# A change to a kernel

A Trainium2 kernel in raw Bass. Each change is traced through the code before it is run; then its result is given, and at the end why.

## The inputs

From the reference program:

~~~python
kernel_name = 'mk_xattn_ffn_d1_seqx_r4_7ac368'
~~~

The reference program's inputs, by name, type and shape:

~~~text
x: float32 [16, 256, 256]
ctx_1024: float32 [16, 256, 256]
mask_1x1xSxS2_ik0: int32 [1, 1, 256, 256]
L0_xattn_Wq_w: float32 [256, 256]
L0_xattn_Wq_b: float32 [256]
L0_xattn_Wk_w: float32 [256, 256]
L0_xattn_Wk_b: float32 [256]
L0_xattn_Wv_w: float32 [256, 256]
L0_xattn_Wv_b: float32 [256]
L0_xattn_Wo_w: float32 [256, 256]
L0_xattn_Wo_b: float32 [256]
L0_ffn_gate_w: float32 [8, 256]
L0_ffn_experts_gate_up: float32 [8, 704, 256]
L0_ffn_experts_down: float32 [8, 256, 352]
L0_ffn_shared_gate_w: float32 [704, 256]
L0_ffn_shared_up_w: float32 [704, 256]
L0_ffn_shared_down_w: float32 [256, 704]
L0_ffn_shared_expert_gate_w: float32 [1, 256]
~~~

## The kernel

This version passes the check below. Parts that the changes do not touch are left out, as marked.

~~~python
import concourse.bass as bass
from concourse import mybir
from contextlib import ExitStack
FP32 = mybir.dt.float32
FP16 = mybir.dt.float16
BF16 = mybir.dt.bfloat16
INT32 = mybir.dt.int32
UINT32 = mybir.dt.uint32
ALU = mybir.AluOpType
ACT = mybir.ActivationFunctionType
AX = mybir.AxisListType
P = 128
D = 256
NB = 16
SEQ = 256
TOK = NB * SEQ
NT = TOK // P
TT = SEQ // P
DC = D // P
H = 16
DK = D // H
NP = H // 2
HG = 4
NE = 8
INTER = 352
NX = NE + 2
IC = [128, 128, 96]
FW = 2 * DC * INTER + len(IC) * D
UP0 = DC * INTER
DOWN0 = 2 * DC * INTER
ROWS = 48
EPS = 1e-5
MASKED = 2.0 ** 30
SCALE = DK ** -0.5
BLK = 512
NBLK = TOK // BLK
BT = BLK // P
TOPK = 2
NTILE = TOPK * TOK // P + NE - 1
TERMS = ((0, 0), (1, 0), (0, 1))
def block_kernel(nc, x, ctx, mask, w_in, bias_in, w_o, ffn_in, gate_in, ident_in, consts_in, out, qk_scratch, m_scratch,
                 den_scratch, hrow_dram, hT_dram, sw_dram, sorted_rows, sorted_out):
    with ExitStack() as life:
        sb = lambda stack, n, s, t: stack.enter_context(nc.sbuf_tensor(n, s, t))
        sem = lambda n: life.enter_context(nc.semaphore(n))
# ... lines 46 to 58 left out
def attention(nc, sb, sem, xr, fwh, fwl, ident, identh, sel, chosen, wsel, wshared, x, ctx, mask, w_in, bias_in, w_o,
              ffn_in, gate_in, ident_in, qk_scratch, m_scratch, den_scratch, hrow_dram, hT_dram, sw_dram, sorted_rows):
    NG = NE + 1
    with ExitStack() as here:
        t = lambda n, s, d: sb(here, n, s, d)
        pt = lambda n, s: here.enter_context(nc.psum_tensor(n, s, FP32))
        WA = 3 * DC * D + HG * D
        STAGE = FW // 2
# ... lines 67 to 108 left out
        hn = xn
        hrow = t("hrow", [P, TT, 2 * D], FP16)
        hT = t("hT", [P, 2, DC, SEQ], FP16)
        g32 = t("g32", [P, DC, NG], FP32)
        gh = t("gh", [P, DC, NG], FP16)
        gl = t("gl", [P, DC, NG], FP16)
        lg = t("lg", [P, TT, NG], FP32)
        ex = t("ex", [P, TT, NG], FP32)
        top = t("top", [P, TT], FP32)
        tot = t("tot", [P, TT], FP32)
        cmp_ = t("cmp", [P, TT, NE, NE], FP32)
        rank = t("rank", [P, TT, NE], FP32)
        zeros = t("zeros", [P, D], FP16)
        ps_st = [pt(f"ps_st{i}", [P, 4 * SEQ]) for i in range(2)]
        ps_o = pt("ps_o", [P, HG * SEQ])
        ps_m = [pt(f"ps_m{i}", [P, 2 * SEQ]) for i in range(2)]
        WQ, WK, WV, WO = 0, DC * D, 2 * DC * D, 3 * DC * D
        s_x = [sem(f"s_x{i}") for i in range(8)]
        s_c = sem("s_c")
        s_aw = sem("s_aw"); s_bias = sem("s_bias"); s_mi = sem("s_mi"); s_id = sem("s_id")
        s_fw = sem("s_fw"); s_sw = sem("s_sw"); s_fwd = sem("s_fwd"); s_wo = sem("s_wo")
        s_awh = sem("s_awh"); s_awl = sem("s_awl")
        s_const = sem("s_const"); s_ones = sem("s_ones"); s_wv = sem("s_wv")
        s_bh = sem("s_bh"); s_bl = sem("s_bl")
        s_idb = sem("s_idb")
        s_nz = sem("s_nz"); s_mbf = sem("s_mbf"); s_mbq = sem("s_mbq"); s_mbT = sem("s_mbT"); s_mbk = sem("s_mbk")
        s_anyb = sem("s_anyb"); s_any33 = sem("s_any33")
        s_stat = sem("s_stat"); s_pow = sem("s_pow"); s_xn = sem("s_xn")
        s_xt = sem("s_xt"); s_ct = sem("s_ct")
        s_xh = sem("s_xh"); s_xl = sem("s_xl"); s_ch = sem("s_ch"); s_cl = sem("s_cl")
        s_q = sem("s_q"); s_k = sem("s_k"); s_v = sem("s_v")
        s_qh = sem("s_qh"); s_ql = sem("s_ql"); s_kh = sem("s_kh"); s_kl = sem("s_kl"); s_vx = sem("s_vx")
        s_qw = sem("s_qw"); s_kw = sem("s_kw")
        s_qk = [sem(f"s_qk{i}") for i in range(3)]
        s_s = sem("s_s"); s_mx = sem("s_mx"); s_mt = sem("s_mt"); s_nm = sem("s_nm"); s_mw = sem("s_mw")
        s_mr = [sem(f"s_mr{i}") for i in range(3)]
        s_st = sem("s_st"); s_e = sem("s_e"); s_pv = sem("s_pv")
        s_oc = sem("s_oc"); s_dw = sem("s_dw"); s_dr = sem("s_dr"); s_rc = sem("s_rc"); s_rw = sem("s_rw"); s_rr = sem("s_rr")
        s_n = sem("s_n"); s_onh = sem("s_onh"); s_onl = sem("s_onl")
        s_o = sem("s_o"); s_res = sem("s_res")
        s_free = [sem(f"s_free{i}") for i in range(2)]
        s_dch = sem("s_dch"); s_pch = sem("s_pch"); s_ach = sem("s_ach")
        s_g = sem("s_g"); s_gh = sem("s_gh"); s_gl = sem("s_gl"); s_idh = sem("s_idh"); s_zero = sem("s_zero"); s_zs = sem("s_zs")
        s_st2 = sem("s_st2"); s_pow2 = sem("s_pow2"); s_hn = sem("s_hn"); s_rh = sem("s_rh"); s_rl = sem("s_rl")
        s_hw = sem("s_hw"); s_ht = sem("s_ht"); s_th = sem("s_th"); s_tw = sem("s_tw"); s_rt = sem("s_rt")
        s_sub = sem("s_sub"); s_ex = sem("s_ex"); s_route = sem("s_route")
        order = ["mask", "any"]
        slots = {0: ("mt", "rt"), 1: ("xt",), 2: ("ct",), 3: ("q",), 4: ("k",), 5: ("v",), 6: ("ht",), 7: ("o",)}
        lag = {"mt": 2, "xt": 0, "ct": 0, "q": 0, "k": 0, "v": 0, "o": 4, "ht": 5, "rt": 6}
        ITER = NB + 7
        LAG_S, LAG_T, LAG_V = 8, 20, 21
        def uses(i, u):
            return [(kind, i - lag[kind]) for kind in slots[u] if 0 <= i - lag[kind] < NB]
        for i in range(ITER):
            for u in range(8):
                order += uses(i, u)
        use = {k: n for n, k in enumerate(order)}
        bank = lambda k: ps_m[use[k] % 2]
        def wait_bank(eng, k):
            if use[k] // 2:
                eng.wait_ge(s_free[use[k] % 2], use[k] // 2)
        def units(i, u):
            g = 8 * i + u
            found = []
            for late in (LAG_S, LAG_T, LAG_V):
                found.append(divmod(g - late, 8) if 0 <= g - late < 8 * NB else None)
            return found
        pair, before = {}, {}
        held = [None, None]
        for i in range(ITER):
            for u in range(8):
                s, st, _ = units(i, u)
                for kind, unit, alone, own in (("S", s, 8 * i + u < LAG_T, 0), ("T", st, 8 * i + u >= 8 * NB + LAG_S, 1)):
                    if unit:
                        k = (kind, 8 * unit[0] + unit[1])
                        pair[k] = k[1] % 2 if alone else own
                        before[k] = held[pair[k]]
                        held[pair[k]] = k
        def wait_pair(eng, k):
            if before[k]:
                eng.wait_ge(s_mx if before[k][0] == "S" else s_e, before[k][1] + 1)
        halves = [(e, part) for e in [NE, NE + 1, *range(NE)] for part in range(2)]
        EXTRA = len(halves) - NB
        due, j = {}, 0
        for i in range(1, NB + 1):
            due[i] = [[j], [j + 1] if 5 <= i < 5 + EXTRA else []]
            j += len(due[i][0]) + len(due[i][1])
        place = lambda e: e if e < NE else e - TOPK
        def dividing(i, u):
            g = 8 * i + u - LAG_V - 7
            return [(b, g - 8 * b) for b in range(max(0, g // 8 - 1), min(NB, g // 8 + 1)) if 0 <= g - 8 * b <= 6]
        free = lambda k: s_free[use[k] % 2]
        block = here.enter_context(nc.Block())
        @block.sync
        def _(eng):
            xv = x.rearrange("(n p) d -> p n d", p=P)
            cv = ctx.rearrange("(b t p) d -> b p t d", p=P, t=TT)
            def load_c(b):
                if b:
                    eng.wait_ge(s_ct, b)
                eng.dma_start(c32[:, :, :], cv[b, :, :, :]).then_inc(s_c, 16)
            eng.dma_start(xr[:, 0:4, :], xv[:, 0:4, :]).then_inc(s_x[0], 16)
            eng.dma_start(mi[:, :, :], mask.rearrange("(t p) k -> p t k", p=P)).then_inc(s_mi, 16)
            eng.dma_start(ident[:, :], ident_in).then_inc(s_id, 16)
            eng.dma_start(aw32[:, 0:WV], w_in[:, 0:WV]).then_inc(s_aw, 16)
            load_c(0)
            eng.dma_start(b32[0:1, :], bias_in).then_inc(s_bias, 16)
            eng.dma_start(b32[32:33, :], bias_in).then_inc(s_bias, 16)
            eng.dma_start(wv32[:, :], w_in[:, WV:WO]).then_inc(s_wv, 16)
            eng.dma_start(g32[:, :, :], gate_in.rearrange("(c p) e -> p c e", p=P)).then_inc(s_g, 16)
            for n in range(1, 8):
                eng.dma_start(xr[:, 4 * n:4 * n + 4, :], xv[:, 4 * n:4 * n + 4, :]).then_inc(s_x[n], 16)
            eng.wait_ge(s_awl, 1)
            eng.dma_start(aw32[:, 0:HG * D], w_o).then_inc(s_wo, 16)
            def load_half(j):
                eng.wait_ge(s_awl, 3 + j)
                if j and halves[j - 1][0] >= NE:
                    e, part = halves[j - 1]
                    cols = slice(part * STAGE, (part + 1) * STAGE)
                    for n, w in enumerate((fwh, fwl)):
                        eng.dma_start(sw_dram[e - NE, n, :, cols], w[:, place(e), cols]).then_inc(s_sw, 16)
                e, part = halves[j]
                eng.dma_start(aw32[:, :], ffn_in[e, :, part * STAGE:(part + 1) * STAGE]).then_inc(s_fw, 16)
            for i in range(ITER):
                for j in due.get(i, ((), ()))[0]:
                    load_half(j)
                if 0 < i <= 2 * NE:
                    if i == 1:
                        eng.wait_ge(s_zero, 1)
                    first, last = ((i - 1) * NTILE) // (2 * NE), (i * NTILE) // (2 * NE)
                    eng.dma_start(sorted_rows[first * P:last * P, :].rearrange("(p n) (l w) -> p (n l) w", p=P, l=2),
                                  zeros[:, :].unsqueeze(1).broadcast_to([P, 2 * (last - first), D])).then_inc(s_zs, 16)
                b = i - 2
                if 0 <= b < NB:
                    eng.wait_ge(s_nm, b + 1)
                    eng.dma_start(m_scratch[b, :, :], nm[:, :]).then_inc(s_mw, 16)
                    eng.wait_ge(s_mw, 16 * (b + 1))
                    mv_ = m_scratch[b, :, :].rearrange("(h p) t -> h p t", h=2)
                    for hh in range(2):
                        eng.dma_start(qs[b % 3][64 * hh + ROWS:64 * hh + ROWS + 1, :, :],
                                      mv_[hh:hh + 1, :, :]).then_inc(s_mr[b % 3], 16)
                if i < NB:
                    if i + 1 < NB:
                        load_c(i + 1)
                    for what, hl, s_lo, s_w in ((0, qhl, s_ql, s_qw), (1, khl, s_kl, s_kw)):
                        eng.wait_ge(s_lo, i + 1)
                        eng.dma_start(qk_scratch[i, what, :, :, :, :].rearrange("l h r t -> r l h t"),
                                      hl[:, :, :, :]).then_inc(s_w, 16)
                    if i == 0:
                        eng.wait_ge(s_const, 8)
                    if i >= 3:
                        eng.wait_ge(s_st, 8 * (i - 2))
                    for what, dst, s_w, parts in ((0, qs[i % 3], s_qw, (0, 0, 1)), (1, ks[i % 3], s_kw, (0, 1, 0))):
                        eng.wait_ge(s_w, 16 * (i + 1))
                        for hh in range(2):
                            for n, part in enumerate(parts):
                                row = 64 * hh + 16 * n
                                src = qk_scratch[i, what, part, hh, :, :].rearrange("(p d) t -> d p t", d=DK)
                                eng.dma_start(dst[row:row + DK, :, :], src).then_inc(s_qk[i % 3], 16)
                for j in due.get(i, ((), ()))[1]:
                    load_half(j)
        @block.gpsimd
        def _(eng):
            chain = [0]
            def link(ins):
                chain[0] += 1
                ins.then_inc(s_pch, 1)
                eng.wait_ge(s_pch, chain[0])
            eng.memset(neghalf[:, :], -0.5).then_inc(s_const, 1)
            eng.wait_ge(s_const, 1)
            def power(b):
                eng.wait_ge(s_stat, b + 1)
                if b >= 2:
                    eng.wait_ge(s_xn, b - 1)
                link(eng.tensor_scalar(ve[b % 2][:, :], mv[b % 2][:, :, 1], EPS, None, ALU.add))
                eng.tensor_tensor(rstd[b % 2][:, :], ve[b % 2][:, :], neghalf[:, 0:TT], ALU.pow).then_inc(s_pow, 1)
            for i in range(2):
                eng.memset(ks[i][:, :, :], 1.0).then_inc(s_const, 1)
                eng.memset(vx[i][:, :, :, :], 1.0).then_inc(s_const, 1)
            eng.memset(zeros[:, :], 0.0).then_inc(s_zero, 1)
            power(0)
            eng.wait_ge(s_awh, 1)
            eng.tensor_tensor(awl[:, 0:WV], aw32[:, 0:WV], awh[:, 0:WV], ALU.subtract).then_inc(s_awl, 1)
            power(1)
            eng.memset(rb[:, :], 0.0).then_inc(s_const, 1)
            eng.memset(ks[2][:, :, :], 1.0).then_inc(s_const, 1)
            eng.memset(vx[2][:, :, :, :], 1.0).then_inc(s_const, 1)
            eng.wait_ge(s_const, 8)
            eng.wait_ge(s_awh, 2)
            eng.tensor_tensor(awl[:, WV:WO], wv32[:, :], awh[:, WV:WO], ALU.subtract).then_inc(s_awl, 1)
            eng.wait_ge(s_wo, 16)
            link(eng.tensor_copy(awh[:, WO:WA], aw32[:, 0:HG * D]))
            eng.tensor_tensor(awl[:, WO:WA], aw32[:, 0:HG * D], awh[:, WO:WA], ALU.subtract).then_inc(s_awl, 1)
            def split_half(j):
                e, part = halves[j]
                hi, lo = (w[:, place(e), part * STAGE:(part + 1) * STAGE] for w in (fwh, fwl))
                eng.wait_ge(s_fw, 16 * (j + 1))
                if e == place(NE):
                    eng.wait_ge(s_sw, 16 * 8)
                eng.tensor_copy(hi, aw32[:, :]).then_inc(s_fwd, 1)
                eng.wait_ge(s_fwd, j + 1)
                eng.tensor_tensor(lo, aw32[:, :], hi, ALU.subtract).then_inc(s_awl, 1)
            for i in range(ITER):
                if 2 <= i + 1 < NB:
                    power(i + 1)
                b = i - 5
                if 0 <= b < NB:
                    eng.wait_ge(s_st2, b + 1)
                    if b >= 2:
                        eng.wait_ge(s_hn, b - 1)
                    link(eng.tensor_scalar(fve[:, :], fmv[b % 2][:, :, 1], EPS, None, ALU.add))
                    eng.tensor_tensor(frstd[b % 2][:, :], fve[:, :], neghalf[:, :], ALU.pow).then_inc(s_pow2, 1)
                for j in due.get(i, ((), ()))[0]:
                    if i <= NB:
                        split_half(j)
                b = i - 4
                if 0 <= b < NB:
                    heads = o32
                    eng.wait_ge(s_rr, 64 * (b + 1))
                    eng.wait_ge(s_oc, b + 1)
                    eng.tensor_tensor(heads[:, :], heads[:, :], rb[:, :], ALU.mult).then_inc(s_n, 1)
                    eng.wait_ge(s_onh, b + 1)
                    eng.tensor_tensor(onl[:, :, :], heads[:, :].rearrange("p (g t) -> p g t", g=HG), onh[:, :, :],
                                      ALU.subtract).then_inc(s_onl, 1)
                for j in due.get(i, ((), ()))[1 if i <= NB else 0]:
                    split_half(j)
        @block.scalar
        def _(eng):
            eng.wait_ge(s_aw, 16)
            eng.activation(awh[:, 0:WV], aw32[:, 0:WV], ACT.Copy).then_inc(s_awh, 1)
            eng.wait_ge(s_bias, 32)
            eng.wait_ge(s_ones, 1)
            eng.activation(bhl[0:1, :], b32[0:1, :], ACT.Copy).then_inc(s_bh, 1)
            eng.activation(bh2[32:33, :], b32[32:33, :], ACT.Copy).then_inc(s_bh, 1)
            eng.wait_ge(s_id, 16)
            eng.activation(identb[:, :], ident[:, :], ACT.Copy).then_inc(s_idb, 1)
            eng.activation(identh[:, :], ident[:, :], ACT.Copy).then_inc(s_idh, 1)
            eng.wait_ge(s_mbT, 1)
            eng.activation(mb_k[:, :, :], bank("mask")[:, :].rearrange("p (t q) -> p t q", t=TT), ACT.Copy).then_inc(s_mbk, 1)
            eng.wait_ge(s_anyb, 1)
            eng.activation(any33[:, :], bank("any")[0:33, 0:SEQ], ACT.Copy).then_inc(s_any33, 1)
            eng.wait_ge(s_mbk, 1)
            eng.wait_ge(s_any33, 1)
            eng.nop().then_inc(s_free[0], 1)
            eng.nop().then_inc(s_free[1], 1)
            for i in range(ITER):
                for u in range(8):
                    if i == 0 and u == 3:
                        eng.wait_ge(s_wv, 16)
                        eng.activation(awh[:, WV:WO], wv32[:, :], ACT.Copy).then_inc(s_awh, 1)
                        eng.wait_ge(s_g, 16)
                        eng.activation(gh[:, :, :], g32[:, :, :], ACT.Copy).then_inc(s_gh, 1)
                    for kind, b in uses(i, u):
                        if kind == "ht":
                            eng.wait_ge(s_ht, b + 1)
                            if b:
                                eng.wait_ge(s_rt, b)
                                eng.wait_ge(s_tw, 16 * b)
                            eng.activation(hT[:, :, :, :].rearrange("p l c t -> p (l c t)"),
                                           bank((kind, b))[:, :].bitcast(FP16), ACT.Copy).then_inc(s_th, 1)
                            eng.wait_ge(s_th, b + 1)
                            eng.nop().then_inc(free((kind, b)), 1)
                        elif kind == "mt":
                            eng.wait_ge(s_mt, b + 1)
                            if b:
                                eng.wait_ge(s_mw, 16 * b)
                            eng.activation(nm[:, :], bank((kind, b))[0:H, 0:SEQ], ACT.Copy, scale=-1.0).then_inc(s_nm, 1)
                            eng.wait_ge(s_nm, b + 1)
                            eng.nop().then_inc(free((kind, b)), 1)
                        elif kind in ("xt", "ct"):
                            s_in, dst, s_out, s_used = (s_xt, xT[0], s_xh, s_q) if kind == "xt" else (s_ct, cT[0], s_ch, s_v)
                            eng.wait_ge(s_in, b + 1)
                            if b:
                                eng.wait_ge(s_used, b)
                            eng.activation(dst[:, :], bank((kind, b))[:, :], ACT.Copy).then_inc(s_out, 1)
                        elif kind in ("q", "k"):
                            s_in, dst, s_out, s_used = (s_q, qhl, s_qh, s_qw) if kind == "q" else (s_k, khl, s_kh, s_kw)
                            eng.wait_ge(s_in, b + 1)
                            if b:
                                eng.wait_ge(s_used, 16 * b)
                            eng.activation(dst[:, 0, :, :], bank((kind, b))[:, :].rearrange("p (h t) -> p h t", h=2),
                                           ACT.Copy).then_inc(s_out, 1)
                        elif kind == "v":
                            eng.wait_ge(s_v, b + 1)
                            if b == 0:
                                eng.wait_ge(s_const, 8)
                            if b >= 3:
                                eng.wait_ge(s_pv, 4 * (b - 2))
                            for tt in range(TT):
                                last = eng.activation(vx[b % 3][:, tt, :, 0:DK],
                                                      bank((kind, b))[:, tt * D:(tt + 1) * D].rearrange("p (h d) -> p h d", h=H),
                                                      ACT.Copy)
                                last.then_inc(s_vx, 1)
                            eng.wait_ge(s_vx, 2 * b + 2)
                            eng.nop().then_inc(free((kind, b)), 1)
                    _, st, pv = units(i, u)
                    if st:
                        n = 8 * st[0] + st[1]
                        eng.wait_ge(s_st, n + 1)
                        if n >= 4:
                            eng.wait_ge(s_pv, (n - 4) // 2 + 1)
                        eng.activation(pe_[n % 4][:, :, :], ps_st[pair["T", n]][:, :].rearrange("p (h q) -> p h q", h=4), ACT.Exp,
                                       scale=SCALE).then_inc(s_e, 1)
                    if pv and pv[1] == 7:
                        b = pv[0]
                        eng.wait_ge(s_pv, 4 * b + 4)
                        if b:
                            eng.wait_ge(s_onl, b)
                        eng.activation(o32[:, :], ps_o[:, :], ACT.Copy).then_inc(s_oc, 1)
                    b = i - 5
                    if u == 3 and 0 <= b < NB:
                        eng.wait_ge(s_hn, b + 1)
                        if b:
                            eng.wait_ge(s_hw, 16 * b)
                            eng.wait_ge(s_ht, b)
                        eng.activation(hrow[:, :, 0:D], hn[:, :, :], ACT.Copy).then_inc(s_rh, 1)
                    if u == 5 and 0 <= b < NB:
                        eng.wait_ge(s_rh, b + 1)
                        eng.wait_ge(s_rl, b + 1)
                        eng.dma_start(hrow_dram.rearrange("(n p) c -> p n c", p=P)[:, TT * b:TT * b + TT, :],
                                      hrow[:, :, :]).then_inc(s_hw, 16)
                    if u == 7 and 0 <= b < NB:
                        eng.dma_start(hT_dram[b, :, :], hT[:, :, :, :].rearrange("p l c t -> p (l c t)"))\
                            .then_inc(s_tw, 16)
                    b = i - 6
                    if u == 1 and 0 <= b < NB:
                        eng.wait_ge(s_sub, b + 1)
                        eng.activation(ex[:, :, 0:NE], ex[:, :, 0:NE], ACT.Exp).then_inc(s_ex, 1)
                        eng.activation(ex[:, :, NE:NG], lg[:, :, NE:NG], ACT.Exp, scale=-1.0).then_inc(s_ex, 1)
                    for b, step in dividing(i, u):
                        if step == 0:
                            eng.wait_ge(s_oc, b + 1)
                            eng.dma_start(den_scratch[b, 0, :].rearrange("(j c) -> j c", j=4),
                                          o32[DK:P:32, :]).then_inc(s_dw, 16)
                        elif step == 1:
                            eng.wait_ge(s_dw, 16 * (b + 1))
                            if b:
                                eng.wait_ge(s_rw, 16 * b)
                            eng.dma_start(den[:, :], den_scratch[b, 0, :].rearrange("(p c) -> p c", p=P)).then_inc(s_dr, 16)
                        elif step == 3:
                            eng.wait_ge(s_rc, b + 1)
                            eng.dma_start(den_scratch[b, 1, :].rearrange("(p c) -> p c", p=P), den[:, :]).then_inc(s_rw, 16)
                        elif step == 4:
                            eng.wait_ge(s_rw, 16 * (b + 1))
                            if b:
                                eng.wait_ge(s_n, b)
                            for j in range(4):
                                row = den_scratch[b, 1:2, j * HG * SEQ:(j + 1) * HG * SEQ]
                                eng.dma_start(rb[32 * j:32 * j + DK, :], row.broadcast_to([DK, HG * SEQ])).then_inc(s_rr, 16)
                        elif step == 6:
                            eng.wait_ge(s_n, b + 1)
                            if b:
                                eng.wait_ge(s_o, b)
                            eng.activation(onh[:, :, :], o32[:, :].rearrange("p (g t) -> p g t", g=HG),
                                           ACT.Copy).then_inc(s_onh, 1)
            eng.wait_ge(s_hw, 16 * NB)
            eng.wait_ge(s_tw, 16 * NB)
            eng.wait_ge(s_zs, 16 * 2 * NE)
            eng.wait_ge(s_sw, 16 * 8)
        @block.vector
        def _(eng):
            chain = [0]
            def link(ins):
                chain[0] += 1
                ins.then_inc(s_dch, 1)
                eng.wait_ge(s_dch, chain[0])
            def stats(b):
                eng.wait_ge(s_x[b // 2], 16)
                if b >= 2:
                    eng.wait_ge(s_pow, b - 1)
                for tt in range(TT):
                    last = eng.bn_stats(st6[:, tt, :], xr[:, TT * b + tt, :])
                link(last)
                for tt in range(TT):
                    last = eng.bn_aggr(mv[b % 2][:, tt, :], st6[:, tt, :])
                link(last)
                eng.nop().then_inc(s_stat, 1)
            def normalise(b):
                eng.wait_ge(s_pow, b + 1)
                link(eng.tensor_tensor(rsa[:, :], rstd[b % 2][:, :], anyq[:, :], ALU.mult))
                if b:
                    eng.wait_ge(s_xt, b)
                if b >= 6:
                    eng.wait_ge(s_rl, b - 5)
                for tt in range(TT):
                    last = eng.tensor_scalar(xn[:, tt, :], xr[:, TT * b + tt, :], mv[b % 2][:, tt, 0:1],
                                             rsa[:, tt:tt + 1], ALU.subtract, ALU.mult)
                last.then_inc(s_xn, 1)
                eng.wait_ge(s_xn, b + 1)
            def route(b):
                rows = slice(TT * b, TT * b + TT)
                eng.wait_ge(s_ex, 2 * b + 2)
                link(eng.tensor_reduce(tot[:, :], ex[:, :, 0:NE], axis=AX.X, op=ALU.add))
                link(eng.reciprocal(tot[:, :], tot[:, :]))
                sc = lg[:, :, 0:NE]
                link(eng.tensor_tensor(sc, ex[:, :, 0:NE], tot[:, :].unsqueeze(2).broadcast_to([P, TT, NE]), ALU.mult))
                yield
                by_e = sc.unsqueeze(3).broadcast_to([P, TT, NE, NE])
                by_j = sc.unsqueeze(2).broadcast_to([P, TT, NE, NE])
                link(eng.tensor_tensor(cmp_[:, :, :, :], by_j, by_e, ALU.is_gt))
                link(eng.tensor_reduce(rank[:, :, :], cmp_[:, :, :, :], axis=AX.X, op=ALU.add))
                link(eng.tensor_tensor(cmp_[:, :, :, :], by_j, by_e, ALU.is_equal))
                yield
                eng.memset(sel[:, rows, 0:1], 0.0)
                for e in range(1, NE):
                    last = eng.tensor_reduce(sel[:, rows, e:e + 1], cmp_[:, :, e, 0:e], axis=AX.X, op=ALU.add)
                link(last)
                link(eng.tensor_tensor(rank[:, :, :], rank[:, :, :], sel[:, rows, :], ALU.add))
                eng.tensor_scalar(sel[:, rows, :], rank[:, :, :], float(TOPK), None, ALU.is_lt)
                for j in range(TOPK):
                    last = eng.tensor_scalar(chosen[j][:, rows, :], rank[:, :, :], float(j), None, ALU.is_equal)
                link(last)
                yield
                for j in range(TOPK):
                    link(eng.tensor_tensor(ex[:, :, 0:NE], chosen[j][:, rows, :], sc, ALU.mult))
                    last = eng.tensor_reduce(wsel[:, j, rows], ex[:, :, 0:NE], axis=AX.X, op=ALU.add)
                    link(last)
                link(eng.tensor_scalar(ex[:, :, NE:NG], ex[:, :, NE:NG], 1.0, None, ALU.add))
                link(eng.reciprocal(wshared[:, rows].unsqueeze(2), ex[:, :, NE:NG]))
            eng.memset(bhl[:, :], 0.0)
            eng.memset(ones33[:, :], 1.0).then_inc(s_ones, 1)
            stats(0)
            stats(1)
            eng.wait_ge(s_mi, 16)
            link(eng.tensor_scalar(nz[:, :, :], mi[:, :, :], 0, None, ALU.not_equal))
            link(eng.tensor_reduce(anyq[:, :], nz[:, :, :], axis=AX.X, op=ALU.max))
            link(eng.tensor_scalar(nz[:, :, :], nz[:, :, :], 1.0, MASKED, ALU.subtract, ALU.mult))
            for tt in range(TT):
                last = eng.tensor_scalar(nz[:, tt, :], nz[:, tt, :], anyq[:, tt:tt + 1], None, ALU.mult)
            last.then_inc(s_mbf, 1)
            eng.wait_ge(s_mbf, 1)
            eng.tensor_copy(mb_q[:, :, :], nz[:, :, :]).then_inc(s_mbq, 1)
            eng.wait_ge(s_bh, 2)
            eng.tensor_tensor(bhl[32:33, :], b32[32:33, :], bh2[32:33, :], ALU.subtract).then_inc(s_bl, 1)
            for i in range(ITER):
                for u in range(8):
                    s, _, _ = units(i, u)
                    if s:
                        b, n = s
                        qt, hg = divmod(n, HG)
# ... lines 549 to 551 left out
                        eng.tensor_reduce(mx[b % 2][:, qt, :].rearrange("p (h g j) -> p h g j", h=2, g=HG)[:, :, hg, :],
                                          ps_st[pair["S", 8 * b + n]][:, :].rearrange("p (h j k) -> p h j k", h=2, j=2),
                                          axis=AX.X, op=ALU.max).then_inc(s_mx, 1)
                    if u == 0 and i == 0:
                        normalise(0)
# ... lines 557 to 563 left out
                    for kind, b in uses(i, u):
                        if kind == "o":
# ... lines 566 to 579 left out
                            eng.nop().then_inc(s_st2, 1)
                        elif kind == "rt":
                            eng.wait_ge(s_rt, b + 1)
                            logits = bank((kind, b))[:, 0:16 * TT].rearrange("p (t c) -> p t c", c=16)[:, :, 0:NG]
                            link(eng.tensor_copy(lg[:, :, :], logits))
                            eng.nop().then_inc(free((kind, b)), 1)
                            link(eng.tensor_reduce(top[:, :], lg[:, :, 0:NE], axis=AX.X, op=ALU.max))
                            eng.tensor_tensor(ex[:, :, 0:NE], lg[:, :, 0:NE],
                                              top[:, :].unsqueeze(2).broadcast_to([P, TT, NE]), ALU.subtract).then_inc(s_sub, 1)
                        elif kind in ("xt", "ct"):
                            s_in, (hi, lo), s_out, s_used = (s_xh, xT, s_xl, s_q) if kind == "xt" else (s_ch, cT, s_cl, s_v)
                            eng.wait_ge(s_in, b + 1)
                            eng.tensor_tensor(lo[:, :], bank((kind, b))[:, :], hi[:, :], ALU.subtract).then_inc(s_out, 1)
                            eng.wait_ge(s_out, b + 1)
                            eng.nop().then_inc(free((kind, b)), 1)
                        elif kind in ("q", "k"):
                            s_in, hl, s_out = (s_qh, qhl, s_ql) if kind == "q" else (s_kh, khl, s_kl)
                            eng.wait_ge(s_in, b + 1)
                            eng.tensor_tensor(hl[:, 1, :, :], bank((kind, b))[:, :].rearrange("p (h t) -> p h t", h=2),
# ... lines 599 to 620 left out
                    if 2 <= u <= 5 and 0 <= b < NB:
                        next(routing, None)
                    for b, step in dividing(i, u):
                        if step == 2:
                            eng.wait_ge(s_dr, 16 * (b + 1))
                            eng.reciprocal(den[:, :], den[:, :]).then_inc(s_rc, 1)
        @block.tensor
        def _(eng):
# ... lines 629 to 659 left out
            def values(b, hg):
                eng.wait_ge(s_e, 8 * b + 2 * hg + 2)
                if hg == 0:
                    eng.wait_ge(s_vx, 2 * b + 2)
                if hg == 0 and b:
                    eng.wait_ge(s_oc, b)
                for kt in range(TT):
                    for j in range(4):
                        last = mm(ps_o[32 * j:32 * j + 32, hg * SEQ:(hg + 1) * SEQ], vx[b % 3][:, kt, 4 * hg + j, :],
                                  pe_[(8 * b + 2 * hg + kt) % 4][:, 2 * (j % 2) + j // 2, :], start=kt == 0, stop=kt == TT - 1)
                last.then_inc(s_pv, 1)
            def transposes(kind, b, src):
                wait_bank(eng, (kind, b))
                o = bank((kind, b))
                for dc in range(DC):
                    for tt in range(TT):
                        at = dc * SEQ + tt * P
                        last = eng.transpose(o[:, at:at + P], src[:, tt, dc * P:(dc + 1) * P], ident[:, :])
                return last
            def project(kind, b, w0, srcT, ones, bias):
                wait_bank(eng, (kind, b))
                o = bank((kind, b))
                for hh in range(2):
                    oo = o[:, hh * SEQ:(hh + 1) * SEQ]
                    mm(oo, bhl[:, bias * D + hh * P:bias * D + (hh + 1) * P], ones, start=True, stop=False)
                    for dc in range(DC):
                        at = w0 + dc * D + hh * P
                        for wl, xl in TERMS:
                            w = (awh, awl)[wl]
                            last = mm(oo, w[:, at:at + P], srcT[xl][:, dc * SEQ:(dc + 1) * SEQ], start=False,
                                      stop=dc == DC - 1 and xl == 1)
                return last
            eng.wait_ge(s_id, 16)
            eng.wait_ge(s_mbf, 1)
# ... lines 694 to 704 left out
            for i in range(ITER):
                for u in range(8):
# ... lines 707 to 709 left out
                    for kind, b in uses(i, u):
                        if kind == "o":
# ... lines 712 to 722 left out
                            last.then_inc(s_o, 1)
                        elif kind == "ht":
                            wait_bank(eng, (kind, b))
                            eng.wait_ge(s_rh, b + 1)
# ... lines 727 to 729 left out
                            o = bank((kind, b))[:, :].bitcast(FP16)
                            for part in range(2 * DC):
                                for tt in range(TT):
                                    at = part * SEQ + tt * P
                                    last = eng.transpose(o[:, at:at + P], hrow[:, tt, part * P:(part + 1) * P], identh[:, :])
                            last.then_inc(s_ht, 1)
                        elif kind == "rt":
                            wait_bank(eng, (kind, b))
                            eng.wait_ge(s_th, b + 1)
# ... lines 739 to 746 left out
                            last.then_inc(s_rt, 1)
                        elif kind == "mt":
                            wait_bank(eng, (kind, b))
                            eng.wait_ge(s_mx, 8 * b + 8)
                            for tt in range(TT):
                                last = eng.transpose(bank((kind, b))[0:H, tt * P:(tt + 1) * P], mx[b % 2][:, tt, :], ident[:, :])
                            last.then_inc(s_mt, 1)
                        elif kind == "xt":
                            eng.wait_ge(s_xn, b + 1)
                            transposes(kind, b, xn).then_inc(s_xt, 1)
                        elif kind == "ct":
                            eng.wait_ge(s_c, 16 * (b + 1))
                            transposes(kind, b, c32).then_inc(s_ct, 1)
                        elif kind == "q":
                            if b == 0:
                                eng.wait_ge(s_awl, 1)
# ... lines 763 to 765 left out
                            project(kind, b, WQ, xT, any33[:, :], 0).then_inc(s_q, 1)
                        elif kind == "k":
                            eng.wait_ge(s_cl, b + 1)
                            project(kind, b, WK, cT, ones33[:, :], 1).then_inc(s_k, 1)
                        elif kind == "v":
                            wait_bank(eng, (kind, b))
                            if b == 0:
# ... lines 773 to 787 left out
def ffn(nc, sb, sem, xr, fwh, fwl, ident, identh, sel, chosen, wsel, wshared, consts_in, hrow_dram, hT_dram,
        sw_dram, sorted_rows, sorted_out, out):
    with ExitStack() as here:
        t = lambda n, s, d: sb(here, n, s, d)
        pt = lambda n, s: here.enter_context(nc.psum_tensor(n, s, FP32))
        NGB = 4
# ... lines 794 to 836 left out
        HB = 4
        steps = [(blk, e) for blk in range(NBLK) for e in range(2)]
        half_steps = 2 * HB
        NC = len(IC)
# ... lines 841 to 843 left out
        def _(eng):
            eng.dma_start(consts[:, :], consts_in).then_inc(f_c, 16)
            def load_w(i):
                e, cols = pieces[i]
                eng.dma_start(sw[:, e, :, cols], sw_dram[e, :, :, cols].rearrange("l p w -> p l w")).then_inc(f_w[i], 16)
            def load_T(blk):
                if blk >= 2:
                    eng.wait_ge(f_ud, NC * 2 * (blk - 1))
                eng.dma_start(hT[blk % 2][:, :, :, :, :].rearrange("p b l c t -> p b (l c t)"),
                              hT_dram[2 * blk:2 * blk + 2, :, :].rearrange("b p c -> p b c")).then_inc(f_ht[blk % 2], 16)
            load_w(0)
            load_T(0)
            load_w(1)
            eng.dma_start(hrow[:, :, :], hrow_dram.rearrange("(n p) c -> p n c", p=P)).then_inc(f_hr, 16)
            load_w(2)
            load_w(3)
            load_T(1)
            for blk in range(2, HB + 1):
                load_T(blk)
            def load(k):
                if k == 0:
                    eng.wait_ge(f_sc, 16 * 2 * NT)
                if k >= 3:
                    eng.wait_ge(r_t, k - 2)
                eng.dma_start(xg[k % 3][:, :], sorted_rows[k * P:(k + 1) * P, :]).then_inc(r_x[k % 3], 16)
            for k in range(NTILE):
                load(k)
            for blk in range(HB + 1, NBLK):
                load_T(blk)
            ov = out.rearrange("(n p) d -> p n d", p=P)
            for blk in range(NBLK):
                eng.wait_ge(r_add, BT * (blk + 1))
                eng.wait_ge(f_acc, 4 * (blk + 1))
                eng.dma_start(ov[:, BT * blk:BT * (blk + 1), :], xr[:, BT * blk:BT * (blk + 1), :]).then_inc(f_out, 16)
            eng.wait_ge(f_out, 16 * NBLK)
        @block.gpsimd
        def _(eng):
            eng.wait_ge(f_slot, 2)
            eng.wait_ge(f_hr, 16)
            for n in range(NT):
                for j in range(2):
                    eng.indirect_dma_start(sorted_rows, bass.IndirectOffsetOnAxis(slot[:, j, n:n + 1], 0),
                                           hrow[:, n, :], None).then_inc(f_sc, 16)
            for k in range(NTILE):
                eng.wait_ge(r_ys, k + 1)
                eng.dma_start(sorted_out[k * P:(k + 1) * P, :], ys[k % 3][:, :]).then_inc(r_st[k % 3], 16)
            for i in range(3):
                eng.wait_ge(r_st[i], 16 * len(range(i, NTILE, 3)))
            for n in range(NT):
                if n >= NGB:
                    eng.wait_ge(r_add, n - NGB + 1)
                for j in range(2):
                    eng.indirect_dma_start(ya[n % NGB][:, j, :], None, sorted_out,
                                           bass.IndirectOffsetOnAxis(slot[:, j, n:n + 1], 0)).then_inc(r_ga[n % NGB], 16)
        @block.scalar
        def _(eng):
            def shared(n):
                for c, m in enumerate(IC):
                    k = NC * n + c
                    eng.wait_ge(f_gd, k + 1)
                    if k >= 2:
                        eng.wait_ge(f_hf, k - 1)
                    eng.activation(gs[k % 2][0:m, :], ps_g[k % 2][0:m, :], ACT.Silu).then_inc(f_si, 1)
                    eng.wait_ge(f_hf, k + 1)
                    if n >= 2:
                        eng.wait_ge(f_dn, 2 * (n - 1))
                    eng.activation(hh[n % 2][0:m, c, :], hf[k % 2][0:m, :], ACT.Copy).then_inc(f_hh, 1)
            for n in range(half_steps):
                shared(n)
            for k in range(NTILE + 2):
                if k < NTILE:
                    eng.wait_ge(r_g, k + 1)
                    if k >= 2:
                        eng.wait_ge(r_hf, k - 1)
                    else:
                        eng.wait_ge(f_hf, NC * half_steps)
                    eng.activation(gs[k % 2][:, 0:INTER], ps_g[k % 2][:, 0:INTER], ACT.Silu).then_inc(r_si, 1)
                if 0 <= k - 1 < NTILE:
                    eng.wait_ge(r_ht, k)
                    if k - 1 >= 2:
                        eng.wait_ge(r_y, k - 2)
                    else:
                        eng.wait_ge(f_dn, 2 * half_steps)
                    eng.activation(hh[(k - 1) % 2][:, :, 0:P],
                                   ps_d[1 + (k - 1) % 2][:, 0:3 * P].rearrange("p (c t) -> p c t", c=3),
                                   ACT.Copy).then_inc(r_hh, 1)
                if 0 <= k - 2 < NTILE:
                    eng.wait_ge(r_y, k - 1)
                    if k - 2 >= 3:
                        eng.wait_ge(r_st[(k - 2) % 3], 16 * ((k - 2) // 3))
                    eng.activation(ys[(k - 2) % 3][:, :], ps_d[3][:, 0:D], ACT.Copy).then_inc(r_ys, 1)
            for n in range(half_steps, len(steps)):
                shared(n)
        @block.vector
        def _(eng):
            chain = [0]
            def link(ins):
                chain[0] += 1
                ins.then_inc(f_dch, 1)
                eng.wait_ge(f_dch, chain[0])
# ... lines 944 to 946 left out
            link(eng.tensor_copy(scan[0][:, :, :], total))
            cur, step = 0, 1
            while step < NT:
                eng.tensor_copy(scan[1 - cur][:, 0:step, :], scan[cur][:, 0:step, :])
                link(eng.tensor_tensor(scan[1 - cur][:, step:NT, :], scan[cur][:, step:NT, :],
                                       scan[cur][:, 0:NT - step, :], ALU.add))
                cur, step = 1 - cur, 2 * step
            c3 = cmp_[:, 0:NE * NT].rearrange("p (e n) -> p e n", e=NE)
            link(eng.tensor_tensor(c3, scan[cur][:, NT - 1, :].unsqueeze(2).broadcast_to([P, NE, NT]),
                                   tile_starts.unsqueeze(1).broadcast_to([P, NE, NT]), ALU.is_gt))
            link(eng.tensor_reduce(ntl[:, :], c3, axis=AX.X, op=ALU.add))
            link(eng.tensor_copy(ends[0][:, :], ntl[:, :]))
            at, step = 0, 1
            while step < NE:
                eng.tensor_copy(ends[1 - at][:, 0:step], ends[at][:, 0:step])
                link(eng.tensor_tensor(ends[1 - at][:, step:NE], ends[at][:, step:NE], ends[at][:, 0:NE - step], ALU.add))
                at, step = 1 - at, 2 * step
            ce = cmp_[0:1, 0:NTILE * (NE - 1)].rearrange("p (n e) -> p n e", e=NE - 1)
            link(eng.tensor_tensor(ce, ends[at][0:1, 0:NE - 1].unsqueeze(1).broadcast_to([1, NTILE, NE - 1]),
# ... lines 966 to 979 left out
            def combine(n):
                blk, e = steps[n]
                for j in range(BT):
                    if j % 2 == 0:
                        eng.wait_ge(f_dn, 2 * n + j // 2 + 1)
                    if j == 0 and n:
                        eng.wait_ge(f_acc, 2 * n)
                    tile = xr[:, BT * blk + j, :]
                    src = ps_d[2 * (n % 2) + j // 2][:, (j % 2) * D:(j % 2 + 1) * D]
                    last = eng.scalar_tensor_tensor(tile, src, wshared[:, BT * blk + j:BT * blk + j + 1], tile, ALU.mult, ALU.add)
                    if j % 2:
                        last.then_inc(f_acc, 1)
            def shared(n):
                for c, m in enumerate(IC):
                    k = NC * n + c
                    eng.wait_ge(f_si, k + 1)
                    eng.wait_ge(f_ud, k + 1)
                    if k >= 2:
                        eng.wait_ge(f_hl, k - 1)
                    eng.tensor_tensor(hf[k % 2][0:m, :], ps_u[k % 2][0:m, :], gs[k % 2][0:m, :], ALU.mult).then_inc(f_hf, 1)
                    eng.wait_ge(f_hh, k + 1)
                    eng.tensor_tensor(hl[n % 2][0:m, c, :], hf[k % 2][0:m, :], hh[n % 2][0:m, c, :],
                                      ALU.subtract).then_inc(f_hl, 1)
            def gathered(n):
                eng.wait_ge(r_ga[n % NGB], 32 * (n // NGB + 1))
                tile = xr[:, n, :]
                if n >= BT * HB and n % BT == 0:
                    eng.wait_ge(f_acc, 4 * (n // BT + 1))
                link(eng.scalar_tensor_tensor(tile, ya[n % NGB][:, 0, :], wsel[:, 0, n:n + 1], tile, ALU.mult, ALU.add))
                eng.scalar_tensor_tensor(tile, ya[n % NGB][:, 1, :], wsel[:, 1, n:n + 1], tile, ALU.mult, ALU.add)\
                    .then_inc(r_add, 1)
# ... lines 1011 to 1018 left out
            def transposed(k):
                eng.wait_ge(r_t, k + 1)
                if k >= 2:
                    eng.wait_ge(r_u, k - 1)
                eng.tensor_copy(xgT[k % 2][:, :, :, :],
                                half_of(ps_d[0])[:, 0:4 * P].rearrange("p (l c t) -> p l c t", l=2, c=DC)).then_inc(r_tx, 1)
# ... lines 1025 to 1041 left out
            for n in range(half_steps, len(steps)):
                shared(n)
                if n > half_steps:
                    combine(n - 1)
                ready = BT * HB if n == half_steps else BT * (steps[n - 1][0] + steps[n - 1][1])
                for _ in range(4):
                    if done < ready:
# ... lines 1049 to 1055 left out
        def _(eng):
# ... lines 1057 to 1061 left out
            def up(n):
# ... lines 1063 to 1067 left out
                for c, m in enumerate(IC):
                    k = NC * n + c
                    for w0, o, s_out in ((0, ps_g[k % 2], f_gd), (UP0, ps_u[k % 2], f_ud)):
                        if n == half_steps and c < 2:
                            eng.wait_ge(r_hf, NTILE)
                        elif k >= 2:
                            eng.wait_ge(f_si if w0 == 0 else f_hf, k - 1)
                        for dc in range(DC):
                            at = w0 + dc * INTER + P * c
# ... lines 1077 to 1107 left out
            def rows_T(k):
                eng.wait_ge(r_x[k % 3], 16 * (k // 3 + 1))
                if k:
                    eng.wait_ge(r_tx, k)
                else:
                    eng.wait_ge(f_acc, 2 * half_steps)
                for part in range(2):
                    for dc in range(DC):
                        at = part * DC + dc
                        last = eng.transpose(half_of(ps_d[0])[:, at * P:(at + 1) * P],
                                             xg[k % 3][:, at * P:(at + 1) * P], identh[:, :])
                last.then_inc(r_t, 1)
# ... lines 1120 to 1122 left out
            for k in range(NTILE + 2):
                if k < NTILE:
                    experts[k] = e = eng.value_load(emap[0:1, k:k + 1], min_val=0, max_val=NE - 1)
                    eng.wait_ge(r_tx, k + 1)
                    for w0, o, s_out in ((0, ps_g[k % 2], r_g), (UP0, ps_u[k % 2], r_u)):
                        if k >= 2:
                            eng.wait_ge(r_si if w0 == 0 else r_hf, k - 1)
                        else:
                            eng.wait_ge(f_hf, NC * half_steps)
                        for dc in range(DC):
# ... lines 1133 to 1166 left out
def kernel(x, ctx_1024, mask_1x1xSxS2_ik0, L0_xattn_Wq_w, L0_xattn_Wq_b, L0_xattn_Wk_w, L0_xattn_Wk_b,
# ... lines 1168 to 1175 left out
    def rows(w):
        return a(w).reshape(DC, P, -1).transpose(1, 0, 2).reshape(P, -1)
    w_in = np.concatenate([rows(a(L0_xattn_Wq_w)[:, halves]), rows(a(L0_xattn_Wk_w)[:, halves]), rows(L0_xattn_Wv_w)], 1)
    bias = np.concatenate([a(L0_xattn_Wq_b)[halves], a(L0_xattn_Wk_b)[halves], a(L0_xattn_Wv_b), a(L0_xattn_Wo_b)])[None]
# ... lines 1180 to 1203 left out
    d = {k: nc.dram_tensor(k, v.shape, mybir.dt.from_np(v.dtype), kind="ExternalInput").ap() for k, v in arrays.items()}
    out = nc.dram_tensor("out_dram", (TOK, D), FP32, kind="ExternalOutput").ap()
    qk_scratch = nc.dram_tensor("qk_scratch", (NB, 2, 2, 2, P, SEQ), FP16, kind="Internal").ap()
    m_scratch = nc.dram_tensor("m_scratch", (NB, H, SEQ), FP16, kind="Internal").ap()
    hrow_dram = nc.dram_tensor("hrow_dram", (TOK, 2 * D), FP16, kind="Internal").ap()
    sw_dram = nc.dram_tensor("sw_dram", (2, 2, P, FW), FP16, kind="Internal").ap()
    hT_dram = nc.dram_tensor("hT_dram", (NB, P, 2 * DC * SEQ), FP16, kind="Internal").ap()
    den_scratch = nc.dram_tensor("den_scratch", (NB, 2, H * SEQ), FP32, kind="Internal").ap()
    sorted_rows = nc.dram_tensor("sorted_rows", (NTILE * P, 2 * D), FP16, kind="Internal").ap()
    sorted_out = nc.dram_tensor("sorted_out", (NTILE * P, D), FP32, kind="Internal").ap()
# ... lines 1214 to 1216 left out
    r = run_bass_kernel_spmd(nc, [arrays], core_ids=[0])
    return r.results[0]["out_dram"].reshape(NB, SEQ, D)
~~~

## The check

Each version is built for the chip and then run in the instruction-level simulator with its race detector on. The run must end, and the outputs must be finite and agree with the reference within bounds. A version can fail by a data race, a semaphore race, a deadlock, NaN or inf, wrong values, a read of memory that it has not written, or a refusal by the build. The simulator fills memory that was never written with NaN and refuses most reads of bytes that still belong to an earlier tile.

## Change 1, to the kernel above

~~~diff
--- before.py
+++ after.py
@@ -196,7 +196,7 @@
         place = lambda e: e if e < NE else e - TOPK
         def dividing(i, u):
             g = 8 * i + u - LAG_V - 7
-            return [(b, g - 8 * b) for b in range(max(0, g // 8 - 1), min(NB, g // 8 + 1)) if 0 <= g - 8 * b <= 6]
+            return [(b, g - 8 * b) for b in range(max(0, g // 8 - 1), min(NB, g // 8 + 1)) if 0 <= g - 8 * b <= 8]
         free = lambda k: s_free[use[k] % 2]
         block = here.enter_context(nc.Block())
         @block.sync
@@ -455,7 +455,7 @@
                             for j in range(4):
                                 row = den_scratch[b, 1:2, j * HG * SEQ:(j + 1) * HG * SEQ]
                                 eng.dma_start(rb[32 * j:32 * j + DK, :], row.broadcast_to([DK, HG * SEQ])).then_inc(s_rr, 16)
-                        elif step == 6:
+                        elif step == 8:
                             eng.wait_ge(s_n, b + 1)
                             if b:
                                 eng.wait_ge(s_o, b)
~~~

### Trace

1. The diff, hunk by hunk.
 - Hunk 1: `dividing` now admits steps up to 8 instead of 6. It is called by the scalar queue and by the vector queue.
 - Hunk 2: the scalar branch that copies `o32` into `onh` and increments `s_onh` moves from `step == 6` to `step == 8`. It touches `o32`, `onh`, `s_n`, `s_o` and `s_onh`.

2. The range in hunk 1. With g = 8i+u-28, the list runs over b = g//8-1 and b = g//8. For b = g//8 the step is 0 to 7. For b = g//8-1 it is 8 to 15, so only step 8 passes, when g is a multiple of 8.
 - First trip: g = 0 (i=3, u=4) gives b = 0 step 0. Here max(0, -1) = 0 and min(16, 1) = 1.
 - g = 8 (i=4, u=4) gives (0, 8) and then (1, 0).
 - Middle: g = 64 (i=11, u=4) gives (7, 8) and then (8, 0).
 - Last: g = 128 (i=19, u=4) has range(15, 16) and gives (15, 8). ITER is 23, so this trip is reached.
 - Negative g: g = -1 gives min(16, 0) = 0, an empty range.
 Every b therefore receives step 8 exactly once, and `s_onh` still totals 16.

3. Do the new steps 7 and 8 disturb the other caller? The vector queue tests only `if step == 2:`, and the scalar chain has no branch for 7 or for the removed 6. That question closes on those comparisons.

4. Place of the new copy against its consumer. Step 8 of b falls at 8i+u = 36+8b, that is i = b+4, u = 4. The tensor use "o" has lag 4 and slot 7, so it falls at i = b+4, u = 7, later by slot. The consumer on gpsimd is `eng.wait_ge(s_onh, b + 1)` in the block `b = i - 4`, after the multiplication that increments `s_n`. The slot order to "o" looks fine, but the neighbours on the scalar queue in the slot u = 4 still have to be examined.

5. What else does scalar issue at (i = b+4, u = 4)? `units` gives the third entry as divmod(8i+u-21, 8). At i=4, u=4 that is divmod(15, 8) = (1, 7), so `if pv and pv[1] == 7:` is taken with its b equal to 1. The lines are:
 - `eng.wait_ge(s_pv, 4 * b + 4)`, a wait for 8.
 - `if b: eng.wait_ge(s_onl, b)`, a wait for `s_onl` >= 1.
 - `eng.activation(o32[:, :], ps_o[:, :], ACT.Copy).then_inc(s_oc, 1)`.
 This block stands before `for b, step in dividing(i, u):` in the body of the same (i, u). Within the slot, the scalar queue meets the `s_onl` wait first and the step 8 copy of b = 0 afterwards.

6. Can `s_onl` reach 1 before that? Its printed increment is on gpsimd: `ALU.subtract).then_inc(s_onl, 1)`, behind `eng.wait_ge(s_onh, b + 1)`, which for b = 0 waits for 1. The printed increment of `s_onh` is the scalar activation now under `step == 8`. For b = 0 it is issued at i=4, u=4, after the blocked wait. The cycle is: scalar waits for `s_onl` 1, gpsimd waits for `s_onh` 1, and scalar's increment of `s_onh` lies behind scalar's own wait. The Trainium skill, on PSUM, states that the ScalarE queue is strict FIFO, and each engine has one instruction stream, so the later activation cannot overtake the wait.

7. Was the old position free of this? Step 6 of b = 0 fell at 8i+u = 34 (i=4, u=2), two slots before the `s_onl` wait at 36, so `s_onh` was raised first. Step 7, at u=3, would also have been ahead. Step 8 is the first to share the slot, and the order inside the body decides against it.

8. Could another engine raise `s_onl`? It would have to be in the left-out tensor or vector lines. The wait protects `o32` of the previous b, and the printed producer of `onl` is gpsimd's subtract. Nothing printed supplies a second increment.

9. Is a race met sooner? Before i=4, u=4 no onh copy has run and no step has moved: steps 0, 1, 3 and 4 keep their slots. `o32` is overwritten only after the `s_onl` wait, so the stall comes before any overwrite. Nothing that precedes the stall has changed.

10. Weighing. The cycle of step 6 depends only on program order and is certain on every schedule, at the second batch. Scalar and gpsimd stop there; tensor then stalls behind `s_oc` and the "o" use. No other fault comes earlier. The forecast is a hang.

Verdict before the run: it deadlocks (chance of passing: 2 in 100).

### Result

The version deadlocked.

~~~text
DeadlockException: Deadlock detected!
simulate(): machine quiescent with 23 timeline(s) still parked — deadlock:
  core 0 I-1063: parked on SemWait { wait: SyncWait { sync_type: semaphore, id: 173, ant_name: Some("s_onl"), wait_mode: sem_ge_imm, wait_value: Some(1), wait_reg: None }, receive_overhead_ns: 8 }
  core 0 I-213: parked on SemWait { wait: SyncWait { sync_type: semaphore, id: 157, ant_name: Some("s_nm"), wait_mode: sem_ge_imm, wait_value: Some(4), wait_reg: None }, receive_overhead_ns: 0 }
  core 0 I-2490: parked on SemWait { wait: SyncWait { sync_type: semaphore, id: 167, ant_name: Some("s_dr"), wait_mode: sem_ge_imm, wait_value: Some(32), wait_reg: None }, receive_overhead_ns: 7 }
  core 0 I-4873: parked on SemWait { wait: SyncWait { sync_type: semaphore, id: 163, ant_name: Some("s_e"), wait_mode: sem_ge_imm, wait_value: Some(18), wait_reg: None }, receive_overhead_ns: 29 }
[cut]
~~~

## Trying a fix

Step 6 found this: I-1063, parked on `s_onl` for 1, is the scalar wait ahead of the step 8 copy raising `s_onh`. The order within the slot is the fault. The repair issues that copy before the wait; moving all of `dividing` would put step 0 before its `s_oc`.

~~~diff
--- before.py
+++ after.py
@@ -410,4 +410,11 @@
                         eng.activation(pe_[n % 4][:, :, :], ps_st[pair["T", n]][:, :].rearrange("p (h q) -> p h q", h=4), ACT.Exp,
                                        scale=SCALE).then_inc(s_e, 1)
+                    for b, step in dividing(i, u):
+                        if step == 8:
+                            eng.wait_ge(s_n, b + 1)
+                            if b:
+                                eng.wait_ge(s_o, b)
+                            eng.activation(onh[:, :, :], o32[:, :].rearrange("p (g t) -> p g t", g=HG),
+                                           ACT.Copy).then_inc(s_onh, 1)
                     if pv and pv[1] == 7:
                         b = pv[0]
@@ -456,10 +463,4 @@
                                 row = den_scratch[b, 1:2, j * HG * SEQ:(j + 1) * HG * SEQ]
                                 eng.dma_start(rb[32 * j:32 * j + DK, :], row.broadcast_to([DK, HG * SEQ])).then_inc(s_rr, 16)
-                        elif step == 8:
-                            eng.wait_ge(s_n, b + 1)
-                            if b:
-                                eng.wait_ge(s_o, b)
-                            eng.activation(onh[:, :, :], o32[:, :].rearrange("p (g t) -> p g t", g=HG),
-                                           ACT.Copy).then_inc(s_onh, 1)
             eng.wait_ge(s_hw, 16 * NB)
             eng.wait_ge(s_tw, 16 * NB)
~~~

At step 8 of batch b the copy now raises `s_onh` to b + 1, gpsimd can raise `s_onl`, and only then is `o32` overwritten. Step 0 of the next batch stays after the `s_oc` increment. Each batch still gets one copy, the last at i = 19. The remaining risk is a wait at u = 3 or 4, or in left-out lines, that needs the delayed `s_onh`; the printed ones depend on earlier batches, so a pass is likely. Chance of passing: 93 in 100.

The patched version passed the check.

The run confirms that the order within slot u = 4 was the fault and that step 8 can stay there; no chip run was made. The patch cures it, keeps the whole change, and gives up the slots of other scalar work between this copy and the `s_onl` wait. By the printed lines, `elif step == 7:` was another place; it was not run. "the printed ones depend on earlier batches" is false: at u = 4 the `s_k` wait is for batch i.

## Why change 1 failed

An increment that another engine needs before it can satisfy a wait must be issued ahead of that wait on its own engine. This follows from the printed program order and from each engine running one stream in order. Before the change the `onh` copy stood two slots ahead of the `s_onl` wait, which protected these lines. A chip would hang too, since each engine runs its own stream in order.

The trace in hindsight. The forecast was right. Steps 5 and 6 decided it.

Two steps are false in part. Step 9 says that `o32` is overwritten only after the `s_onl` wait and that nothing before the stall has changed. Gpsimd's in-place multiplication writes `heads`, which is `o32`, without that wait, and the `onh` copy of b = 0 that used to precede the stall at u = 2 is gone; only scalar's copy of b = 1 into `o32` is held back.

Step 10 says "tensor then stalls behind `s_oc` and the "o" use". The wait in `values`, `8 * b + 2 * hg + 2`, equals 18 for b = 2, hg = 0, and a stream is parked on `s_e` 18, likely tensor. `values` meets that wait before its `s_oc` wait, and "o" of b = 0 comes only at slot 39. The tensor loop's lines are partly left out, so that claim was a guess.

The failing run settles step 8's doubt about another source of `s_onl`: none arrived. The patched version passed with the copy still at step 8, so the later slot was harmless in itself. No second fault showed.

To carry over. When a step of a software-pipelined schedule is moved to a later slot, list every wait that the same engine issues between the old place and the new one, those earlier in the new slot's body included, and check whether any of them depends, directly or through another engine, on the moved instruction's own increment.
